# A change to a kernel

A Trainium2 kernel in raw Bass. Each change is traced through the code before it is run; then its result is given, and at the end why.

## The inputs

The reference program's inputs, by name, type and shape:

~~~text
L0_attn_x: float32 [4, 512, 128]
L0_attn_ln_g: float32 [128]
L0_attn_ln_b: float32 [128]
L0_attn_mh_g: float32 [8, 64]
L0_attn_mh_b: float32 [8, 64]
L0_attn_W_up_l: float32 [256, 128]
L0_attn_b_up_l: float32 [256]
L0_attn_W_up_r: float32 [512, 128]
L0_attn_b_up_r: float32 [512]
L0_attn_W_down: float32 [128, 512]
L0_attn_b_down: float32 [128]
L0_attn_conv_w: float32 [4]
L0_attn_conv_b: float32 []
L0_attn_W_skip: float32 [512, 256]
L0_attn_b_skip: float32 [512]
L0_attn_W_i: float32 [8, 256]
L0_attn_b_i: float32 [8]
L0_attn_W_f: float32 [8, 256]
L0_attn_b_f: float32 [8]
L0_attn_W_o: float32 [512, 256]
L0_attn_b_o: float32 [512]
L0_attn_W_q: float32 [512, 256]
L0_attn_b_q: float32 [512]
L0_attn_W_k: float32 [512, 256]
L0_attn_b_k: float32 [512]
L0_attn_W_v: float32 [512, 256]
L0_attn_b_v: float32 [512]
L0_ffn_w_router: float32 [128, 8]
L0_ffn_w1: float32 [8, 128, 512]
L0_ffn_b1: float32 [8, 512]
L0_ffn_w2: float32 [8, 512, 128]
L0_ffn_b2: float32 [8, 128]
~~~

## The kernel

This version passes the check below. Parts that the changes do not touch are left out, as marked.

~~~python
import math
from contextlib import ExitStack
import concourse.bass as bass
from concourse import mybir
F32 = mybir.dt.float32
F32R = mybir.dt.float32r
BF16 = mybir.dt.bfloat16
I32 = mybir.dt.int32
U32 = mybir.dt.uint32
ALU = mybir.AluOpType
ACT = mybir.ActivationFunctionType
AX_X = mybir.AxisListType.X
P = 128
D = 128
NT = 16
NB = 4
NC = 4
S = NC * P
# ... lines 19 to 25 left out
H = 8
HD = 64
HID = H * HD
NP_ = H // 2
# ... lines 30 to 52 left out
    def do(self, ins):
        self.did(ins)
        self.eng.wait_ge(self.sem, self.base + self.n)
# ... lines 56 to 58 left out
        self.before = self.base + self.n
# ... lines 60 to 63 left out
def macaron(nc, x, consts, colpack, rowpack, w_router, w1, w2, b2, wul, wult, wurt, wqt, wkt, wskt, wvt, wot,
# ... lines 65 to 69 left out
    with ExitStack() as ctx:
        def sb(name, shape, dt=F32):
            return ctx.enter_context(nc.sbuf_tensor(name, shape, dt))
# ... lines 73 to 89 left out
        WQH, WKH, WSKH = (sb(name, [P, 2, HID], F32R) for name in ("WQH", "WKH", "WSKH"))
        XCH = sb("XCH", [P, 2, 512], F32R)
        WVH, WOH, WURH, XTH = (sb(name, [P, HID], F32R) for name in ("WVH", "WOH", "WURH", "XTH"))
        WQL, WKL, WSKL = (sb(name, [P, 2, HID], F32R) for name in ("WQL", "WKL", "WSKL"))
# ... lines 94 to 118 left out
        SELQ = sb("SELQ", [P, NC, H * P], BF16)
# ... lines 120 to 146 left out
        MHALF = sb("MHALF", [P, NT])
# ... lines 148 to 164 left out
        F15 = sb("F15", [P, P])
        FL = sb("FL", [P, 2, P])
        AG = sb("AG", [P, 2, P])
        MM = sb("MM", [P, P])
        REST = sb("REST", [P, P])
        MHI, MMID = sb("MHI", [P, P], BF16), sb("MMID", [P, P], BF16)
        M3 = sb("M3", [P, P], BF16)
        ENDS, CARRY = sb("ENDS", [P, 2, NC]), sb("CARRY", [P, 2, NC])
        MIN, MINC = sb("MIN", [P, NC + 1]), sb("MINC", [P, NC])
        PAIR = sb("PAIR", [P, 2])
        GM = sb("GM", [P, 2, NC * NP_])
        IO = sb("IO", [P, 192])
        WHERE = sb("WHERE", [P, 16])
        SELR, DECLQ, HEADS = (sb(name, [P, P]) for name in ("SELR", "DECLQ", "HEADS"))
        CMASK, ROWM, PICK = sb("CMASK", [P, NC]), sb("ROWM", [P, NC * NP_]), sb("PICK", [P, NC, H])
        NMU, BIF = sb("NMU", [P, 2]), sb("BIF", [P, 2])
        AC = sb("AC", [P, NC, H])
        EW = sb("EW", [P, NC, H])
        DEC = sb("DEC", [P, NC, NP_])
        MINB = sb("MINB", [P, NC, NP_])
        E1 = sb("E1", [P, NP_, P])
        QS = sb("QS", [P, NP_, P])
        KW = sb("KW", [P, 2, H, HD])
        VX = sb("VX", [P, 2, H, HD + 1])
        RTH = sb("RTH", [P, HID])
        xn_flat = XN0[:, :, :].rearrange("p t w -> p (t w)")
        OT = xn_flat[:, 0:2 * HID].rearrange("p (i n) -> p i n", i=2)
        GR23 = sb("GR23", [P, 2, HID])
        GR = [xn_flat[:, 2 * HID:3 * HID], xn_flat[:, 3 * HID:4 * HID], GR23[:, 0, :], GR23[:, 1, :]]
        SK = [HT[:, i, :, :].rearrange("p c t -> p (c t)") for i in range(2)] + [SK23[:, i, :] for i in range(2)]
        DT = WVT[:, :, :].rearrange("p i (m t) -> p i m t", t=P)
        PT = WOT[:, :, :].rearrange("p i (m t) -> p i m t", t=P)
        w1r_flat = W1R[:, :, :].rearrange("p i n -> p (i n)")
        H2S = [w1r_flat[:, 0:HID].rearrange("p (h d) -> p h d", h=H),
               YB[:, :, :].rearrange("p j d -> p (j d)").rearrange("p (h d) -> p h d", h=H)]
# ... lines 200 to 206 stand in the diff
        CREDIT = sb("CREDIT", [1, 13])
        x_loaded = [sem(f"x_loaded_{q}") for q in range(4)]
        first_loaded, consts_loaded, cols_loaded = sem("first_loaded"), sem("consts_loaded"), sem("cols_loaded")
        ffn_loaded, attn_loaded = sem("ffn_loaded"), sem("attn_loaded")
        cleared, constants_cast = sem("cleared"), sem("constants_cast")
        counted, picks_ready = sem("counted"), sem("picks_ready")
        bif_scaled, bif_full, carry_ready = sem("bif_scaled"), sem("bif_full"), sem("carry_ready")
        fill_made, out_stored = sem("fill_made"), sem("out_stored")
        slots_filled = [sem(f"slots_filled_{f}") for f in range(2)]
        dve_step, pool_step = sem("dve_step"), sem("pool_step")
        def per_ffn(name):
            return [sem(f"{name}_{f}") for f in range(2)]
        def per_ffn_ring(name, n=RING):
            return [[sem(f"{name}_{f}_{i}") for i in range(n)] for f in range(2)]
        var_ready, rstd_ready, xn_ready = per_ffn("var_ready"), per_ffn("rstd_ready"), per_ffn("xn_ready")
        xt_full, xt_copied, logits_full = per_ffn("xt_full"), per_ffn("xt_copied"), per_ffn("logits_full")
        shifted, exp_ready, onehot_ready = per_ffn("shifted"), per_ffn("exp_ready"), per_ffn("onehot_ready")
        ranks_full, pos_ready, scattered = per_ffn("ranks_full"), per_ffn("pos_ready"), per_ffn("scattered")
        eid_ready, xb_loaded = per_ffn("eid_ready"), per_ffn_ring("xb_loaded")
        xbt_full, xbt_copied, w1_copied = per_ffn("xbt_full"), per_ffn("xbt_copied"), per_ffn("w1_copied")
        idx_copied = per_ffn("idx_copied")
        h_full, relu_act, relu_dve = per_ffn("h_full"), per_ffn("relu_act"), per_ffn("relu_dve")
        y_full, y_ready, y_sent = per_ffn("y_full"), per_ffn("y_ready"), per_ffn_ring("y_sent")
        y_loaded, ffn_done = per_ffn_ring("y_loaded"), per_ffn("ffn_done")
        folds_ready, fold_full, folds_split = sem("folds_ready"), sem("fold_full"), sem("folds_split")
        skip_bias_ready = sem("skip_bias_ready")
        attn_consts = sem("attn_consts")
        w2_loaded, w_high, w_low = sem("w2_loaded"), sem("w_high"), sem("w_low")
        xt_high, xc_high, xc_low = sem("xt_high"), sem("xc_high"), sem("xc_low")
        a_var, a_rstd, z_ready, u_ready = sem("a_var"), sem("a_rstd"), sem("z_ready"), sem("u_ready")
        ubd_ready = sem("ubd_ready")
        pj_full, pj_free = sem("pj_full"), [sem(f"pj_free_{i}") for i in range(2)]
        tr_full, tr_free = sem("tr_full"), sem("tr_free")
        tanh_ready, xc_ready, rows_ready = sem("tanh_ready"), sem("xc_ready"), sem("rows_ready")
        rth_ready, m3_ready = sem("rth_ready"), sem("m3_ready")
        dm_full, dm_free, st_full, pt_ready = sem("dm_full"), sem("dm_free"), sem("st_full"), sem("pt_ready")
        hv_full, hv_read, cs_ready, qs_ready = sem("hv_full"), sem("hv_read"), sem("cs_ready"), sem("qs_ready")
        cen_ready, sq_ready, hvar_ready = sem("cen_ready"), sem("sq_ready"), sem("hvar_ready")
        hn_ready, outg_ready = sem("hn_ready"), sem("outg_ready")
        PJ = bank[0:2]
        TR, DM = bank[2], bank[3]
        SB = bank[4:6]
        NB_ = bank[6:8]
# ... lines 250 to 256 stand in the diff
        def pj_full_at(b, use):
            return pj_full, b * NPJ + PJ_USES.index(use) + 1
        def pj_read_at(b, use):
            return pj_free[pj_bank(use)], b * (NPJ // 2) + PJ_USES.index(use) // 2 + 2
        DM_USES = ["carry", "columns", *(f"{what}{c}" for c in range(NC) for what in ("even", "odd", "state"))]
        NDM = len(DM_USES)
        def dm_full_at(b, use):
            return dm_full, b * NDM + DM_USES.index(use) + 1
        def dm_read_at(b, use):
            return dm_free, b * NDM + DM_USES.index(use) + 2
        def tr_at(b, use):
            return b * NTR + TR_USES.index(use) + 1
        def tr_read_at(b, use):
            return tr_free, tr_at(b, use) + 1
        def tr_full_at(b, use):
            return tr_full, tr_at(b, use)
        block = ctx.enter_context(nc.Block())
        def over_blocks(eng, turn):
            for j in range(RING):
                turn(j, j, 0)
            with eng.Fori(1, NBLK // RING) as n:
                for j in range(RING):
                    turn(RING * n + j, j, n)
            for j in range(NBLK % RING):
                turn(NBLK // RING * RING + j, j, NBLK // RING)
        GROUPS = [[(0, NT // 2), (NT // 2, NT)], [(0, NT - 4), (NT - 4, NT)]]
        TAIL = NBLK // RING * RING
        @block.sync
        def _(sp):
            for q in range(4):
                sp.dma_start(X[:, 4 * q:4 * q + 4, :], x_v[:, 4 * q:4 * q + 4, :]).then_inc(x_loaded[q], 16)
            sp.dma_start(K[:, FIRST:], consts[:, FIRST:KEPT]).then_inc(consts_loaded, 16)
            sp.dma_start(COLS[:, :], colpack).then_inc(cols_loaded, 16)
            sp.dma_start(BROWS[:, :], rowpack[0:NBROW].partition_broadcast(P)).then_inc(cols_loaded, 16)
            sp.dma_start(ROWS[:, :], rowpack[NBROW:NBROW + NROW].partition_broadcast(P)).then_inc(cols_loaded, 16)
# ... lines 292 to 329 left out
        def _(pool):
            g = nc.gpsimd
            step = Steps(pool, pool_step)
            step.did(g.memset(MHALF[:, :], -0.5))
# ... lines 334 to 337 left out
            step.did(count(0, [[0, 1]], 0, 1))
            step.did(count(1, [[-Q, 3]], -Q, 1))
            step.did(count(4, [[8, 3]], 8, 0))
            step.did(count(8, [[2, 4]], 0, 0))
            step.did(count(16, [[0, 4], [1, Q]], 0, 0))
            step.settle()
            count(144, [[1, NC], [0, H]], 0, 0).then_inc(counted, 1)
            step.did(g.memset(FILL, 0.0))
            step.settle()
            def rstd(f, group):
                lo, hi = GROUPS[f][group]
                pool.wait_ge(var_ready[f], group + 1)
                g.tensor_tensor(LNA[:, 5, lo:hi], LNA[:, 4, lo:hi], MHALF[:, lo:hi], ALU.pow).then_inc(rstd_ready[f], 1)
            def token_numbers(f):
                step.do(g.tensor_copy(XN[f][:, :, D], const("token")))
            def ffn(f):
                if f == 0:
                    rstd(0, 0)
                rstd(f, 1)
                if f == 0:
                    pool.wait_ge(consts_loaded, 16)
                    g.tensor_copy(FILL[:, :, D], const("fill")).then_inc(fill_made, 1)
                    g.memset(ZB[:, :, :], 1.0)
                    g.memset(VX[:, :, :, :], 1.0).then_inc(cleared, 1)
                token_numbers(f)
                pool.wait_ge(slots_filled[f], 16)
                pool.wait_ge(pos_ready[f], 1)
                for t in range(NT):
                    g.indirect_dma_start(out=slots[f], out_offset=bass.IndirectOffsetOnAxis(ap=POS[:, t:t + 1], axis=0),
                                         in_=XN[f][:, t, :], in_offset=None).then_inc(scattered[f], 16)
                for k in range(NBLK):
                    j = k % RING
                    pool.wait_ge(y_ready[f], k + 1)
                    g.indirect_dma_start(out=by_token[f],
                                         out_offset=bass.IndirectOffsetOnAxis(ap=IDX[:, j:j + 1], axis=0),
                                         in_=YB[:, j, :], in_offset=None).then_inc(y_sent[f][j], 16)
            def norms(b):
                pool.wait_ge(a_var, b + 1)
                g.tensor_tensor(LA[:, 6:8, :], LA[:, 4:6, :], MHALF[:, 0:8].rearrange("p (i j) -> p i j", i=2),
                                ALU.pow).then_inc(a_rstd, 1)
            def add_bdown(b):
                pool.wait_ge(u_ready, b + 1)
                g.tensor_tensor(UB[:, :, :], UB[:, :, :],
                                row("bdown", D).unsqueeze(1).to_broadcast([P, 4, D]), ALU.add).then_inc(ubd_ready, 1)
            def head_norm(b, c):
# ... lines 383 to 391 stand in the diff
                g.tensor_tensor(H2[:, :, :].rearrange("p h d -> p (h d)"), H2[:, :, :].rearrange("p h d -> p (h d)"),
                                SK[c], ALU.add).then_inc(hn_ready, 1)
            def sequence(b, last):
                if not last:
                    norms(b + 1)
                else:
                    rstd(1, 0)
                head_norm(b, 0)
                if not last:
                    add_bdown(b + 1)
                for c in range(1, NC):
                    head_norm(b, c)
            ffn(0)
            pool.wait_ge(cols_loaded, 48)
            norms(0)
            add_bdown(0)
            with pool.Fori(0, NB - 1) as b:
                step.loop(b, 3 * NC)
                sequence(b, False)
            step.looped(NB - 1)
            sequence(NB - 1, True)
            ffn(1)
        @block.scalar
        def _(act):
            a = nc.scalar
            act.dma_start(K[:, 0:FIRST], consts[:, 0:FIRST]).then_inc(first_loaded, 16)
            act.dma_start(WR[:, :], w_router).then_inc(first_loaded, 16)
            for dst, src in ((WULT[:, :], wult), (WURT[:, :], wurt), (WQT[:, :, :], wqt),
                             (WKT[:, :, :], wkt), (WSKT[:, :, :], wskt), (WVT[:, :, :], wvt), (WOT[:, :, :], wot),
                             (WIFT[:, :, :], wift), (WDT[:, :, :], wdt)):
                act.dma_start(dst, src).then_inc(attn_loaded, 16)
            def xn_channels(f, q):
                act.wait_ge(xt_full[f], q + 1)
                a.activation(XNT[:, q, :], bank[q % 2][:, :], ACT.Copy).then_inc(xt_copied[f], 1)
            def ffn(f):
# ... lines 427 to 430 left out
                if f == 0:
# ... lines 432 to 435 left out
                    a.activation(SELQ[:, :, :].rearrange("p c (h s) -> p (c h) s", h=H),
                                 PICK[:, :, :].rearrange("p c h -> p (c h)").unsqueeze(2).to_broadcast([P, NC * H, P]),
# ... lines 438 to 484 left out
            def head_qk(b, m):
                use = f"q{m}" if m < 4 else f"k{m - 4}"
                act.wait_ge(*pj_full_at(b, use))
                i = pj_bank(use)
                a.activation(QKT[:, m, :], PJ[i][:, :], ACT.Identity, bias=col("bq", m)).then_inc(pj_free[i], 1)
            def head_columns(b):
# ... lines 491 to 493 left out
                a.activation(AC[:, :, :], cols[:, 0, :, 0:H], ACT.Copy)
                a.activation(EW[:, :, :], cols[:, 1, :, 0:H], ACT.Exp)
                a.activation(MINB[:, :, :], per_chunk[:, 1], ACT.Copy)
                a.activation(DEC[:, :, :], per_chunk[:, 0], ACT.Exp).then_inc(dm_free, 1)
                act.wait_ge(*dm_read_at(b, "columns"))
            def take(b, c, what):
                act.wait_ge(*pj_full_at(b, f"{what}{c}"))
                i = pj_bank(f"{what}{c}")
                if what == "v":
                    a.activation(VX[:, c % 2, :, 0:HD], PJ[i][:, :].rearrange("p (h d) -> p h d", h=H), ACT.Copy)\
                        .then_inc(pj_free[i], 1)
                elif what == "o":
                    a.activation(OT[:, c % 2, :], PJ[i][:, :], ACT.Tanh, scale=0.5).then_inc(pj_free[i], 1)
                elif what == "r":
                    a.activation(RTH[:, :], PJ[i][:, :], ACT.Tanh, scale=0.5).then_inc(rth_ready, 1)
                else:
                    a.activation(SK[c], PJ[i][:, :], ACT.Copy).then_inc(pj_free[i], 1)
            def decays(b, c, hf):
                n = b * NC + c
                act.wait_ge(pt_ready, 2 * n + 1)
                act.wait_ge(*dm_full_at(b, f"{('even', 'odd')[hf]}{c}"))
                for m in range(4):
                    h = 2 * m + hf
                    ins = a.activation(DT[:, hf, m, :], DM[:, m * P:(m + 1) * P], ACT.Exp, bias=AC[:, c, h:h + 1])
                ins.then_inc(dm_free, 1)
            def state_decays(b, c):
                n = b * NC + c
                act.wait_ge(qs_ready, n + 1)
                act.wait_ge(*dm_full_at(b, f"state{c}"))
                for m in range(4):
                    ins = a.activation(E1[:, m, :], DM[:, m * P:(m + 1) * P], ACT.Exp, bias=MINB[:, c, m:m + 1])
                ins.then_inc(dm_free, 1)
            def squares(b, c):
                act.wait_ge(cen_ready, b * NC + c + 1)
                a.activation(SQ[:, :, :], H2S[c % 2][:, :, :], ACT.Square).then_inc(sq_ready, 1)
            def out_t(b, c):
                act.wait_ge(*tr_full_at(b, f"o{c}"))
                a.activation(OUTT[:, :, :].rearrange("p m t -> p (m t)"), TR[:, :], ACT.Copy).then_inc(tr_free, 1)
            def chunk(b, c, last):
# ... lines 533 to 538 stand in the diff
                    take(*nxt, "v")
                if c == 3 and not last:
                    round_xc(b + 1)
                decays(b, c, 1)
                if c:
                    squares(b, c - 1)
                if last and c == 3:
                    xn_channels(1, 1)
                if nxt:
                    take(*nxt, "o")
                if c == 3 and not last:
                    head_gates(b + 1)
                state_decays(b, c)
                if nxt:
                    take(*nxt, "r")
                if c < NC - 1:
                    take(*nxt, "s")
                elif last:
# ... lines 557 to 575 stand in the diff
                head_qk(b + 1, 3)
                out_t(b, 2)
                for m in range(4, 8):
                    head_qk(b + 1, m)
                take(b + 1, 0, "s")
                head_columns(b + 1)
                decays(b + 1, 0, 0)
                out_t(b, 3)
            def split_weights():
                act.wait_ge(y_full[0], NBLK)
                act.wait_ge(attn_consts, 1)
                for high, weights in ((WQH, WQT), (WKH, WKT), (WSKH, WSKT)):
                    a.activation(high[:, :, :], weights[:, :, :], ACT.Copy).then_inc(w_high, 1)
            ffn(0)
            split_weights()
            head_in(0)
            head_silu(0)
            take(0, 0, "v")
            take(0, 0, "o")
            round_xc(0)
            head_gates(0)
            take(0, 0, "r")
            for m in range(8):
                head_qk(0, m)
            take(0, 0, "s")
            head_columns(0)
            decays(0, 0, 0)
            with act.Fori(0, NB - 1) as b:
                sequence(b, False)
            sequence(NB - 1, True)
            ffn(1)
        @block.tensor
        def _(pe):
            t_ = nc.tensor
            def mm(o, l, r, start=True, stop=True):
# ... lines 611 to 615 left out
            def xn_channels(f, q):
# ... lines 617 to 619 left out
                elif f == 1:
# ... lines 621 to 631 left out
            def ffn(f):
# ... lines 633 to 643 left out
                if f == 0:
# ... lines 645 to 659 left out
                    for i in range(2):
                        ins = mm(bank[3 - i][:, 2 * P:2 * P + 1], HEADS[32 * i:32 * i + H, :], col("bif", 0, 32 * i, 32 * i + H))
# ... lines 662 to 729 left out
            def head_carry(b):
                pe.wait_ge(carry_ready, b + 1)
                mm(dm_wait(b, "carry")[:, 0:2 * NC], SELR[:, :], ENDS[:, :, :].rearrange("p i c -> p (i c)"))\
                    .then_inc(dm_full, 1)
            def head_qk(b, high, low, name, between=None):
                if name == "q":
                    pe.wait_ge(xc_low, b + 1)
                for m in range(4):
                    if m == 1 and between:
                        between()
                    dst = pj_wait(b, f"{name}{m}")
                    for j in range(2):
                        at = slice(m * P, (m + 1) * P)
                        ins = mm3(dst[:, :], (high[:, j, at], low[:, j, at]), (XCH[:, j, :], XCL[:, j, :]),
                                  j == 0, j == 1)
                    ins.then_inc(pj_full, 1)
# ... lines 746 to 777 left out
            def state_decays(b, c):
                dm_wait(b, f"state{c}")
                for m in range(4):
                    ins = mm(DM[:, m * P:(m + 1) * P], SELQ[:, c, 2 * m * P + HD:2 * m * P + HD + P], M3[:, :])
                ins.then_inc(dm_full, 1)
            def scores(b, c):
                if c == 0:
                    pe.wait_ge(*pj_read_at(b, "k2"))
                    pe.wait_ge(*pj_read_at(b, "k3"))
                for m in range(4):
                    for hf in range(2):
                        rows = slice(hf * HD, (hf + 1) * HD)
# ... lines 790 to 793 left out
            def from_state(b, c):
# ... lines 795 to 801 left out
                for m in range(4):
                    for hf in range(2):
                        rows = slice(hf * HD, (hf + 1) * HD)
                        mm(NB_[hf][:, m * 65:(m + 1) * 65], QS[rows, m, :], CS[rows, m, :], m == 0, False)
            def to_state(b, c):
                pe.wait_ge(*pj_read_at(b, f"v{c}"))
                pe.wait_ge(*tr_read_at(b, f"k{c}"))
                dst = tr_wait(b, f"u{c}")
                for h in range(H):
                    rows = slice((h % 2) * HD, (h % 2 + 1) * HD)
                    ins = mm(dst[rows, (h // 2) * 65:(h // 2 + 1) * 65], KW[:, c % 2, h, :], VX[:, c % 2, h, :])
                ins.then_inc(tr_full, 1)
            def values(b, c):
                pe.wait_ge(*pj_read_at(b, f"v{c}"))
                for hf in range(2):
                    pe.wait_ge(pt_ready, 2 * (b * NC + c) + hf + 2)
                    for m in range(4):
                        ins = mm(NB_[hf][:, m * 65:(m + 1) * 65], PT[:, hf, m, :], VX[:, c % 2, 2 * m + hf, :],
                                 False, True)
                    ins.then_inc(hv_full, 1)
            def transpose_out(b, c):
                pe.wait_ge(outg_ready, b * NC + c + 2)
                dst = tr_wait(b, f"o{c}")
                for m in range(4):
                    ins = t_.transpose(dst[:, m * P:(m + 1) * P], OUT[:, m * P:(m + 1) * P], ident)
                ins.then_inc(tr_full, 1)
            def down_out(b, c):
                dst = tr_wait(b, f"d{c}")
                for m in range(4):
                    ins = mm(dst[:, 0:D], OUTT[:, m, :], WDT[:, m, :], m == 0, m == 3)
                ins.then_inc(tr_full, 1)
            def chunk(b, c, last):
                more = c < NC - 1
                nxt = (b, c + 1) if more else None if last else (b + 1, 0)
                if c:
                    decays(b, c, 0)
                    scores(b, c)
                else:
                    k_tokens(b, 0)
                if last and c == 3:
                    xn_channels(1, 0)
# ... lines 843 to 848 stand in the diff
                    xn_channels(1, 1)
                if more:
                    k_tokens(b, c + 1)
                elif not last:
                    head_gates(b + 1)
                state_decays(b, c)
                if last and c == 3:
                    xn_channels(1, 2)
                if nxt:
                    project(*nxt, "r")
                if more:
# ... lines 860 to 867 stand in the diff
                if c == 2 and not last:
# ... lines 869 to 875 stand in the diff
            def open_sequence(b):
                head_columns(b)
                pe.wait_ge(m3_ready, b + 1)
                decays(b, 0, 0)
                scores(b, 0)
            def sequence(b, last):
# ... lines 882 to 892 stand in the diff
                open_sequence(b + 1)
                transpose_out(b, 3)
                down_out(b, 3)
            ffn(0)
            head_z(0)
            head_x(0)
            project(0, 0, "v")
            project(0, 0, "o")
            head_gates(0)
            project(0, 0, "r")
            pe.wait_ge(w_low, 1)
            head_qk(0, WQH, WQL, "q", lambda: head_carry(0))
            head_qk(0, WKH, WKL, "k")
            project(0, 0, "s")
            open_sequence(0)
            with pe.Fori(0, NB - 1) as b:
                sequence(b, False)
            sequence(NB - 1, True)
            ffn(1)
        @block.vector
        def _(dve):
            v = nc.vector
            step = Steps(dve, dve_step)
            do, did = step.do, step.did
            def bc(ap, shape):
                return ap.unsqueeze(len(ap.shape)).to_broadcast(shape)
            def moments(st, w, n):
                did(v.tensor_tensor(w[:, 0, :], st[:, :, 1], st[:, :, 4], ALU.add))
                did(v.tensor_tensor(w[:, 1, :], st[:, :, 1], st[:, :, 4], ALU.subtract))
                do(v.tensor_tensor(w[:, 2, :], st[:, :, 2], st[:, :, 5], ALU.add))
                did(v.tensor_scalar(w[:, 0, :], w[:, 0, :], 0.5, None, ALU.mult))
                do(v.scalar_tensor_tensor(out=w[:, 1, :], in0=w[:, 1, :], scalar=0.25, in1=w[:, 1, :],
                                          op0=ALU.mult, op1=ALU.mult))
                do(v.scalar_tensor_tensor(out=w[:, 3, :], in0=w[:, 2, :], scalar=1.0 / n, in1=w[:, 1, :],
                                          op0=ALU.mult, op1=ALU.add))
# ... lines 928 to 933 left out
            def layer_moments(f, group):
# ... lines 935 to 939 left out
                step.settle()
# ... lines 941 to 947 left out
            def ffn(f):
# ... lines 949 to 962 left out
                rev = const("rev").unsqueeze(1).to_broadcast([P, NT, NE])
# ... lines 964 to 973 left out
                do(v.tensor_tensor(CMP[:, :, :], bc(INCL[:, :, NT - 1], [P, NE, NT]),
                                   const("thr").unsqueeze(1).to_broadcast([P, NE, NT]), ALU.is_gt))
# ... lines 976 to 988 left out
                do(v.tensor_tensor(BE[:, :, :], bc(const("blk"), [P, 24, NE]),
                                   EB[:, 1, :].unsqueeze(1).to_broadcast([P, 24, NE]), ALU.is_ge))
# ... lines 991 to 1038 left out
                if f == 0:
                    norm_moments(0)
                    scale_norm(0)
                    combine(0, 1)
                    low_xt(0)
                for q in range(2 - f, 4):
                    combine(f, q)
            def gate_masks():
# ... lines 1047 to 1060 left out
                did(v.tensor_scalar(HEADS[:, :].rearrange("p (a h) -> p a h", h=H),
                                    IO[:, 16:24].unsqueeze(1).to_broadcast([P, P // H, H]), where(10), None,
                                    ALU.is_equal))
                did(v.tensor_scalar(CMASK[:, :], IO[:, 144:144 + NC * H:H], where(4), None, ALU.is_equal))
# ... lines 1065 to 1070 left out
                step.settle()
                heads = IO[:, 16:24].unsqueeze(1).to_broadcast([P, NC, H])
                do(v.tensor_scalar(PICK[:, :, :], heads, where(10), where(0), ALU.is_equal, ALU.mult))
                v.scalar_tensor_tensor(out=PICK[:, :, :].rearrange("p c h -> p (c h)"), in0=IO[:, 144:144 + NC * H],
# ... lines 1075 to 1077 left out
                pairs = IO[:, 16:20].unsqueeze(1).to_broadcast([P, NC, NP_])
                do(v.tensor_scalar(rowm, pairs, where(11), where(1), ALU.is_equal, ALU.mult))
                did(v.tensor_tensor(rowm, rowm, bc(CMASK[:, :], [P, NC, NP_]), ALU.mult))
                did(v.tensor_scalar(DECLQ[:, :].rearrange("p (o e) -> p o e", o=2),
                                    bc(IO[:, 16:18], [P, 2, HD]), where(15), None, ALU.is_equal))
                step.settle()
            def attn_setup():
# ... lines 1085 to 1100 left out
                do(v.tensor_tensor(BSH[:, :, :], COLS[:, COL["bshift"]:COL["bshift"] + 8]
                                   .rearrange("p (j m) -> p j m", j=2),
                                   row("cw", 4).unsqueeze(1).to_broadcast([P, 2, 4]), ALU.mult))
                do(v.tensor_reduce(HBX[:, :], BSH[:, :, :], AX_X, ALU.add))
                did(v.tensor_scalar(HBX[:, :], HBX[:, :], row("cb", 1), 0.5, ALU.add, ALU.mult))
                did(v.tensor_scalar(WKT[:, :, :], WKT[:, :, :], HD ** -0.5, None, ALU.mult))
                did(v.tensor_scalar(COLS[:, COL["bk"]:COL["bk"] + 4], COLS[:, COL["bk"]:COL["bk"] + 4],
                                    HD ** -0.5, None, ALU.mult))
                did(v.tensor_scalar(WDT[:, :, :], WDT[:, :, :], 0.5, None, ALU.mult))
                v.tensor_scalar(col("bif"), col("bif"), 1.0 / CAP, None, ALU.mult).then_inc(bif_scaled, 1)
                for j in range(2):
                    for w in range(2):
                        did(v.tensor_copy(WIF4[:, j, w, :].rearrange("p (i h) -> p i h", h=H),
                                          WIFT[:, j, 32 * w:32 * w + H].unsqueeze(1).to_broadcast([P, COPIES, H])))
# ... lines 1115 to 1129 left out
                step.settle()
# ... lines 1131 to 1134 left out
                step.settle()
                v.memset(MIN[:, :], 0.0).then_inc(attn_consts, 1)
                dve.wait_ge(attn_consts, 1)
            def norm_moments(b):
                for j in range(4):
                    did(v.bn_stats(SA[:, j, :], X[:, bass.ds(b * 4 + j, 1), :].rearrange("p a d -> p (a d)")))
                step.settle()
# ... lines 1142 to 1146 left out
            def scale_norm(b):
                dve.wait_ge(a_rstd, b + 1)
                v.tensor_tensor(ZB[:, :, 1:], UB[:, :, 1:], bc(LA[:, 7, :], [P, 4, D - 1]), ALU.mult).then_inc(z_ready, 1)
                dve.wait_ge(z_ready, b + 1)
                v.tensor_tensor(UB[:, :, :], UB[:, :, :], bc(LA[:, 6, :], [P, 4, D]), ALU.mult).then_inc(u_ready, 1)
# ... lines 1152 to 1155 left out
            def low_weights():
                for i, (low, weights, high) in enumerate(((WQL, WQT, WQH), (WKL, WKT, WKH), (WSKL, WSKT, WSKH))):
                    dve.wait_ge(w_high, i + 5)
                    did(v.tensor_tensor(low[:, :, :], weights[:, :, :], high[:, :, :].bitcast(F32), ALU.subtract))
                step.settle()
                v.memset(CREDIT[:, 0:1], 0.0).then_inc(w_low, 1)
            def low_xt(b):
                dve.wait_ge(xt_high, b + 1)
                v.tensor_tensor(XTL[:, :], PJ[0][:, :], XTH[:, :].bitcast(F32), ALU.subtract).then_inc(pj_free[0], 1)
            def low_xc(b):
                dve.wait_ge(xc_high, b + 1)
                dve.wait_ge(*pj_full_at(b, "gates"))
                v.tensor_tensor(XCL[:, :, :], XC[:, :, :], XCH[:, :, :].bitcast(F32), ALU.subtract).then_inc(xc_low, 1)
            def silu(b):
                dve.wait_ge(tanh_ready, b + 1)
                v.scalar_tensor_tensor(out=XC[:, :, :], in0=TH, scalar=1.0, in1=YH,
                                       op0=ALU.add, op1=ALU.mult).then_inc(xc_ready, 1)
            def reset_state():
                did(v.memset(CS[:, :, 0:HD], 0.0))
                v.memset(CS[:, :, HD:HD + 1], 1.0).then_inc(cs_ready, 1)
            def gate_scans(b):
# ... lines 1177 to 1182 left out
                v.tensor_tensor(ENDS[:, :, :], bc(FL[:, :, P - 1], [P, 2, NC]),
                                CMASK[:, :].unsqueeze(1).to_broadcast([P, 2, NC]), ALU.mult).then_inc(carry_ready, 1)
            def gate_rows(b):
# ... lines 1186 to 1195 left out
                step.settle()
                v.tensor_tensor(GM[:, :, :], bc(PAIR[:, :], [P, 2, NC * NP_]),
                                ROWM[:, :].unsqueeze(1).to_broadcast([P, 2, NC * NP_]), ALU.mult).then_inc(rows_ready, 1)
# ... lines 1199 to 1204 left out
            def take_k(b, c):
# ... lines 1206 to 1208 left out
                v.tensor_tensor(KW[:, c % 2, :, :], TR[:, :].rearrange("p (h d) -> p h d", h=H),
                                bc(EW[:, c, :], [P, H, HD]), ALU.mult).then_inc(tr_free, 1)
# ... lines 1211 to 1215 left out
            def weigh(b, c, hf):
                n = b * NC + c
                dve.wait_ge(st_full, 2 * n + hf + 1)
                dve.wait_ge(*dm_read_at(b, f"{('even', 'odd')[hf]}{c}"))
                v.tensor_tensor(PT[:, hf, :, :].rearrange("p m t -> p (m t)"), SB[hf][:, :],
                                DT[:, hf, :, :].rearrange("p m t -> p (m t)"), ALU.mult).then_inc(pt_ready, 1)
            def scale_q(b, c):
                n = b * NC + c
                dve.wait_ge(*dm_read_at(b, f"state{c}"))
                v.tensor_tensor(QS[:, :, :], QT[:, :, c * P:(c + 1) * P], E1[:, :, :], ALU.mult).then_inc(qs_ready, 1)
            def new_state(b, c):
                dve.wait_ge(*tr_full_at(b, f"u{c}"))
                if c == 0:
                    dve.wait_ge(cs_ready, b + 1)
                do(v.tensor_tensor(CS[:, :, :], CS[:, :, :], bc(DEC[:, c, :], [P, NP_, HD + 1]), ALU.mult))
                v.tensor_tensor(CS[:, :, :], CS[:, :, :], TR[:, 0:260].rearrange("p (m d) -> p m d", m=4),
                                ALU.add).then_inc(tr_free, 1)
                dve.wait_ge(*tr_read_at(b, f"u{c}"))
            def divide(b, c):
                n = b * NC + c
                H2 = H2S[c % 2]
                sums = [NB_[hf][:, 0:260].rearrange("p (m d) -> p m d", m=4) for hf in range(2)]
                h2 = H2[:, :, :].rearrange("p (m two) d -> p two m d", two=2)
                for hf in range(2):
                    dve.wait_ge(hv_full, 2 * n + hf + 1)
                    did(v.tensor_scalar(DN[:, 0, hf, :], sums[hf][:, :, HD], 1.0, 2.0, ALU.max, ALU.mult))
                step.settle()
                do(v.reciprocal(DN[:, 1, :, :], DN[:, 0, :, :]))
                did(v.tensor_tensor(h2[:, 0], sums[0][:, :, 0:HD], bc(DN[:, 1, 0, :], [P, NP_, HD]), ALU.mult))
                step.settle()
                v.tensor_tensor(h2[:, 1], sums[1][:, :, 0:HD], bc(DN[:, 1, 1, :], [P, NP_, HD]), ALU.mult)\
                 .then_inc(hv_read, 1)
                dve.wait_ge(hv_read, n + 2)
            def centre(b, c):
                H2 = H2S[c % 2]
                dve.wait_ge(*pj_read_at(b, f"o{c}"))
                flat = H2[:, :, :].rearrange("p h d -> p (h d)")
                do(v.scalar_tensor_tensor(out=flat, in0=OT[:, c % 2, :], scalar=1.0, in1=flat,
                                          op0=ALU.add, op1=ALU.mult))
                do(v.tensor_reduce(HS[:, 0, :], H2[:, :, :], AX_X, ALU.add))
                do(v.tensor_scalar(HS[:, 0, :], HS[:, 0, :], 1.0 / HD, None, ALU.mult))
                v.tensor_tensor(H2[:, :, :], H2[:, :, :], bc(HS[:, 0, :], [P, H, HD]), ALU.subtract)\
                 .then_inc(cen_ready, 1)
# ... lines 1259 to 1265 stand in the diff
                dve.wait_ge(*pj_read_at(b, f"r{c}"))
                if c:
                    dve.wait_ge(*tr_full_at(b, f"o{c - 1}"))
                v.tensor_tensor(OUT[:, :], H2[:, :, :].rearrange("p h d -> p (h d)"), GR[c], ALU.mult)\
                 .then_inc(outg_ready, 1)
            def update_x(b, c):
                dve.wait_ge(*tr_full_at(b, f"d{c}"))
                t = X[:, bass.ds(b * 4 + c, 1), :].rearrange("p a d -> p (a d)")
                v.tensor_tensor(t, t, TR[:, 0:D], ALU.add).then_inc(tr_free, 1)
            def chunk(b, c, last):
# ... lines 1276 to 1325 stand in the diff
                gate(b, 3)
                if not last:
                    add_u(b + 1)
                    weigh(b + 1, 0, 0)
                update_x(b, 3)
            ffn(0)
            add_u(0)
            reset_state()
            silu(0)
            low_xc(0)
            gate_scans(0)
            take_r(0, 0)
            gate_rows(0)
            weigh(0, 0, 0)
            PER = 62
            with dve.Fori(0, NB - 1) as b:
                step.loop(b, PER)
                sequence(b, False)
            step.looped(NB - 1)
            sequence(NB - 1, True)
            dve.wait_ge(*tr_read_at(NB - 1, "d3"))
            ffn(1)
def _shape_constants(np):
    k = np.zeros((P, NCONST), np.float32)
    def put(name, a):
        at, w = CONST[name]
        k[:a.shape[0], at:at + w] = a
    p, c = np.arange(P)[:, None], np.arange(P)[None, :]
    put("ident", np.eye(P))
    put("tri", p < c)
    put("ones", np.ones((P, P)))
    put("mask", np.tile(np.where(p <= c, 0.0, NEG), (1, 4)))
    for part in range(3):
        k[32 * part:32 * part + H, CONST["sel"][0]:CONST["sel"][0] + H * P] = -np.repeat(np.eye(H), P, axis=1)
    put("decl", (np.arange(H)[:, None] % 2) == (np.arange(P)[None, :] >= HD))
    put("decr", (np.arange(H)[:, None] // 2) == np.arange(NP_)[None, :])
# ... lines 1362 to 1369 left out
def kernel(**inputs):
# ... lines 1371 to 1386 left out
    cols[0:H, COL["bif"]], cols[32:32 + H, COL["bif"]] = a["b_i"], a["b_f"]
# ... lines 1388 to 1390 left out
    gates[:, :, 0:H], gates[:, :, 32:32 + H] = kmajor(a["W_i"]), kmajor(a["W_f"])
# ... lines 1392 to 1409 left out
~~~

## The check

Each version is built for the chip and then run in the instruction-level simulator with its race detector on. The run must end, and the outputs must be finite and agree with the reference within bounds. A version can fail by a data race, a semaphore race, a deadlock, NaN or inf, wrong values, a read of memory that it has not written, or a refusal by the build. The simulator fills memory that was never written with NaN and refuses most reads of bytes that still belong to an earlier tile. The race detector takes semaphore waits and drains, with what follows from them, as order. Queue order serves between TensorE's matmuls and transposes, except in the row-tile case below; on another engine it does not order a compute instruction's write after an earlier compute instruction's read, whatever the distance. It also counts as data races, when nothing orders them, two engines on one PSUM bank and 32-partition quadrant, reads included; two matmuls from different row tiles of one tiling mode into one bank and quadrant; and two Pool instructions in which different Q7 cores both read or both write the same 16 partitions, the cores being counted from each operand's start partition. A wait on an engine's compute instruction covers its earlier compute instructions. Most reads of SBUF or PSUM bytes last written under another tensor's name are refused, padding included.

## Change 1, to the kernel above

~~~diff
--- before.py
+++ after.py
@@ -200,7 +200,7 @@
         SQ = w1r_flat[:, HID:2 * HID].rearrange("p (h d) -> p h d", h=H)
         CS = sb("CS", [P, NP_, HD + 1])
         DN = sb("DN", [P, 2, 2, NP_])
-        HS = sb("HS", [P, 4, H])
+        HS = sb("HS", [P, 6, H])
         OUT = sb("OUT", [P, HID])
         B2R = OUT[:, :].rearrange("p (j d) -> p j d", j=RING)
         OUTT = sb("OUTT", [P, FC, P])
@@ -250,7 +250,7 @@
         PJ_USES = ["z", "x0", "x1", "v0", "o0", "gates", "r0", "q0", "q1", "q2", "q3", "k0", "k1", "k2", "k3", "s0",
                    *(f"{what}{c}" for c in range(1, NC) for what in "vors")]
         NPJ = len(PJ_USES)
-        TR_USES = ["k0", "k1", "u0", "k2", "u1", "k3", "o0", "u2", "d0", "o1", "d1", "o2", "d2", "o3", "d3"]
+        TR_USES = ["k0", "k1", "u0", "k2", "u1", "k3", "u2", "o0", "d0", "o1", "d1", "o2", "d2", "o3", "d3"]
         NTR = len(TR_USES)
         def pj_bank(use):
             return PJ_USES.index(use) % 2
@@ -383,9 +383,9 @@
                 n = b * NC + c
                 H2 = H2S[c % 2]
                 pool.wait_ge(hvar_ready, n + 1)
-                step.do(g.tensor_tensor(HS[:, 3, :], HS[:, 2, :], MHALF[:, 0:H], ALU.pow))
+                step.do(g.tensor_tensor(HS[:, 3 + c % 2 * 2, :], HS[:, 2 + c % 2 * 2, :], MHALF[:, 0:H], ALU.pow))
                 step.do(g.tensor_tensor(H2[:, :, :], H2[:, :, :],
-                                        HS[:, 3, :].unsqueeze(2).to_broadcast([P, H, HD]), ALU.mult))
+                                        HS[:, 3 + c % 2 * 2, :].unsqueeze(2).to_broadcast([P, H, HD]), ALU.mult))
                 step.do(g.tensor_tensor(H2[:, :, :], H2[:, :, :],
                                         row("mhg", HID).rearrange("p (h d) -> p h d", h=H), ALU.mult))
                 pool.wait_ge(*pj_read_at(b, f"s{c}"))
@@ -533,6 +533,8 @@
                 nxt = (b, c + 1) if c < NC - 1 else None if last else (b + 1, 0)
                 if c:
                     decays(b, c, 0)
+                if c == 3:
+                    out_t(b, 0)
                 if last and c == 3:
                     xn_channels(1, 0)
                 if nxt:
@@ -557,19 +559,18 @@
                     xn_channels(1, 2)
                 if c == 2 and not last:
                     head_in(b + 1)
-                if c >= 2:
-                    out_t(b, c - 2)
-                if c == 2 and not last:
                     head_silu(b + 1)
             def sequence(b, last):
                 for c in range(NC):
                     chunk(b, c, last)
                 if last:
+                    out_t(b, 1)
+                    squares(b, 3)
                     out_t(b, 2)
-                    squares(b, 3)
                     out_t(b, 3)
                     return
                 head_qk(b + 1, 0)
+                out_t(b, 1)
                 head_qk(b + 1, 1)
                 squares(b, 3)
                 head_qk(b + 1, 2)
@@ -843,6 +844,8 @@
                 if nxt:
                     project(*nxt, "v")
                 decays(b, c, 1)
+                if c == 3:
+                    down_out(b, 0)
                 if nxt:
                     project(*nxt, "o")
                 if last and c == 3:
@@ -860,8 +863,6 @@
                     project(b, c + 1, "s")
                 if c == 2 and not last:
                     head_z(b + 1)
-                if c >= 2:
-                    transpose_out(b, c - 2)
                 from_state(b, c)
                 if more:
                     to_state(b, c)
@@ -869,7 +870,7 @@
                     head_x(b + 1)
                 values(b, c)
                 if c >= 2:
-                    down_out(b, c - 2)
+                    transpose_out(b, c - 2)
                 if last and c == 3:
                     for q in range(3):
                         logits(1, q)
@@ -882,11 +883,15 @@
                 for c in range(NC):
                     chunk(b, c, last)
                 if last:
+                    down_out(b, 1)
                     for c in (2, 3):
                         transpose_out(b, c)
                         down_out(b, c)
                     return
-                head_qk(b + 1, WQH, WQL, "q", lambda: head_carry(b + 1))
+                def after_first():
+                    down_out(b, 1)
+                    head_carry(b + 1)
+                head_qk(b + 1, WQH, WQL, "q", after_first)
                 transpose_out(b, 2)
                 head_qk(b + 1, WKH, WKL, "k", lambda: down_out(b, 2))
                 project(b + 1, 0, "s")
@@ -1259,7 +1264,7 @@
             def variance(b, c):
                 dve.wait_ge(sq_ready, b * NC + c + 1)
                 do(v.tensor_reduce(HS[:, 1, :], SQ[:, :, :], AX_X, ALU.add))
-                v.tensor_scalar(HS[:, 2, :], HS[:, 1, :], 1.0 / HD, 1e-6, ALU.mult, ALU.add).then_inc(hvar_ready, 1)
+                v.tensor_scalar(HS[:, 2 + c % 2 * 2, :], HS[:, 1, :], 1.0 / HD, 1e-6, ALU.mult, ALU.add).then_inc(hvar_ready, 1)
             def gate(b, c):
                 H2 = H2S[c % 2]
                 dve.wait_ge(hn_ready, b * NC + c + 2)
@@ -1276,50 +1281,51 @@
                 more = c < NC - 1
                 if c:
                     divide(b, c - 1)
+                    weigh(b, c, 0)
+                    if c == 3 and not last:
+                        silu(b + 1)
+                    centre(b, c - 1)
                     if c == 3:
                         update_x(b, 0)
-                        if not last:
-                            silu(b + 1)
-                    centre(b, c - 1)
-                    weigh(b, c, 0)
                 else:
                     take_k(b, 0)
                 if more:
                     take_k(b, c + 1)
-                if c >= 2:
-                    gate(b, c - 2)
                 weigh(b, c, 1)
-                if c == 1 and not last:
-                    scale_norm(b + 1)
-                if c:
-                    variance(b, c - 1)
                 scale_q(b, c)
                 if more:
                     take_r(b, c + 1)
+                elif not last:
+                    low_xc(b + 1)
+                if c:
+                    variance(b, c - 1)
                 if c == 0 and not last:
                     norm_moments(b + 1)
+                if c == 1 and not last:
+                    scale_norm(b + 1)
+                if c == 2 and not last:
+                    low_xt(b + 1)
+                if c >= 2:
+                    gate(b, c - 2)
                 if last and c == 0:
                     layer_moments(1, 0)
                 if last and c == 2:
                     layer_norm(1, 0)
-                if c == 2 and not last:
-                    low_xt(b + 1)
                 if more:
                     new_state(b, c)
-                if c == 3 and not last:
-                    low_xc(b + 1)
+                elif not last:
                     gate_scans(b + 1)
                     take_r(b + 1, 0)
             def sequence(b, last):
                 for c in range(NC):
                     chunk(b, c, last)
                 divide(b, 3)
-                update_x(b, 1)
                 centre(b, 3)
                 gate(b, 2)
                 if not last:
                     reset_state()
                 variance(b, 3)
+                update_x(b, 1)
                 if not last:
                     gate_rows(b + 1)
                 update_x(b, 2)
~~~

### Trace

1. Hunks in order.
- `HS` grows from 4 to 6 rows of 8 fp32, 64 bytes more per partition.
- `TR_USES` swaps `o0` and `u2` (TR, bank 2; `tr_full`, `tr_free`).
- Pool `head_norm`: `HS` rows 2/3 for even c, 4/5 for odd c.
- ACT: `out_t(b,0)` goes to chunk 3 after `decays(b,3,0)`; `head_silu` directly follows `head_in`; `out_t(b,1)` goes after `head_qk(b+1,0)`, or to the last tail.
- PE: `down_out(b,0)` in chunk 3 after `decays(b,3,1)`; transposes 0 and 1 after `values`; `down_out(b,1)` inside the q projection, or in the tail.
- DVE: `variance` uses the alternating row; `weigh(c,0)` precedes `centre`; `update_x`, `gate`, `variance`, `low_xt`, `scale_norm` and `low_xc` move.

2. Does the PE issue order match `TR_USES`? Chunk 0 gives k0, k1, u0. Chunk 1 gives k2, u1. Chunk 2 gives k3, then `to_state` u2, then `transpose_out(b,0)` o0. Chunk 3 gives d0, o1. The q projection calls `after_first` at m=1 for d1, then come o2, d2 (k at m=1), o3, d3. With `last`: d1, o2, d2, o3, d3. The list reads "k3, u2, o0, d0, o1, d1, o2, d2, o3, d3": 15 of 15 agree.

3. Do the readers free TR in that order? For b=0, k3 is use 6, u2 is 7, o0 is 8, d0 is 9. `new_state(2)` waits `tr_full` 7 and raises `tr_free` to 8 with the initial credit. `out_t(0)` waits 8 and raises it to 9, `update_x(0)` to 10. `tr_read_at` is `tr_at + 1`, so these values match. Every increment follows a PE write, and each such write follows the previous read, through `tr_wait`, whose body is left out but is unchanged. ACT and DVE increments therefore cannot overtake one another. At b=2 all values shift by 30 and the relation holds.

4. Can chunk 2 lock? DVE runs `low_xt(b+1)`, `gate(b,0)`, `new_state(b,2)`. `low_xt` needs ACT `head_in`, behind `take` s3. `take` o3 follows `squares(b,1)`, which needs `centre(b,1)`, earlier on DVE. The z bank is bank 0, last used by r3, and `take_r(b,3)` precedes `low_xt`. `gate(b,0)` needs Pool `head_norm(b,0)`, whose `hvar_ready` came in chunk 1. PE o0 waits for both `gate(b,0)` and `new_state(b,2)`, and neither of these waits for o0: `gate` with c=0 skips its `tr_full` wait. Closed.

5. Can chunk 3 lock? `update_x(b,0)` blocks DVE until d0. PE d0 sits after `decays(b,3,1)`, needing ACT `decays(b,3,0)`, and waits for `out_t(b,0)`, the next ACT instruction. v0 of the next sequence uses bank 1 after x0, read by `head_silu` in chunk 2. None of those needs a DVE instruction after `update_x(b,0)`: `weigh(b,3,1)` is needed only by `values(b,3)`, later on PE. `silu(b+1)`, needed by `round_xc`, precedes `update_x`. Closed.

6. Rest of chunk 3. `low_xc(b+1)` waits `xc_high` and the gates projection. PE reaches gates after the o projection, whose bank 0 was freed at x1. ACT `state_decays(b,3)` serves `scale_q(b,3)` after `head_gates`. `variance(b,2)` needs `squares(b,2)`, after `centre(b,2)`. `gate(b,1)` waits o0, issued in chunk 2. PE o1 then waits for d0's read and `gate(b,1)`. Closed.

7. The tail, not last. PE q0 needs `xc_low`; ACT copies q0, then `out_t(b,1)`; PE d1 follows at m=1, then `head_carry`, whose `carry_ready` came in chunk 3. q1 uses bank 0 after r0, read by `take_r(b+1,0)`. ACT copies q1 and runs `squares(b,3)`; DVE passes `variance(b,3)` and reads d1 in `update_x(b,1)`. PE o2 follows q3 and needs `gate(b,2)`, which waited only for o1. In the last sequence ACT runs out_t(1), squares(3), out_t(2), out_t(3), against PE d1, o2, d2, o3, d3. Closed.

8. Is the `HS` reuse ordered? `variance(2)` writes row 2, last read by Pool in `head_norm(0)`; `gate(0)` in chunk 2 waited `hn_ready` for it. `variance(3)` writes row 4 after `gate(1)`. For the next sequence, `gate(2)` and `gate(3)` precede `variance(0)` and `variance(1)`. Pool rows 3 and 5 lie inside `step.do`, so their reads are waited for before the next write. Row 1 has the `do` calls in `centre` between its read and its next write. Each row is written before its read. Counts stay at `PER = 62` and `3 * NC`, since no `did` or `do` is added.

9. H2 halves. `divide(b,2)` rewrites half 0 after `gate(b,0)` read it on DVE; by the check, queue order on DVE does not order a compute instruction's write after an earlier compute instruction's read. The `do` in `new_state(b,2)` comes after that gate and covers it. `divide(b,3)` rewrites half 1 after `gate(b,1)`; even in the last sequence, "do(v.reciprocal(DN[:, 1, :, :]" completes before the first `h2` write and covers the gate.

10. Other reuse moved by the reordering.
- PT: `weigh(b,c,0)` still follows `divide(b,c-1)`, which waits both `hv_full` values.
- OT: `take` o follows `squares(b,c-1)`, hence `centre(b,c-1)`.
- SQ: `squares(c)` needs `centre(c)`, a chunk after the waited reduction in `variance(c-1)`.
- OUT: `gate(1)` waits o0, `gate(2)` o1; `gate(0)` follows d3, issued after o3. "MATMULs start and complete in program order" in the Trainium skill's PSUM page, so d3 covers o3.
- OUTT: `out_t(1)` waits o1, issued after d0; PE d0 waits ACT's increment for o0.
- GR0: `take_r(b+1,0)` follows `gate(b,1)`, which waited o0 and so `gate(b,0)`.
- QKT: q0 waits `xc_low`, still after `scale_q(b,3)`.
- SK0: its rewrite follows `out_t(b,0)` on ACT, which depends through o0 and `gate(0)` on Pool's read.

11. Does the last chunk lose order where `down_out(b,1)` used to stand before `logits(1,q)`? It gave PE a wait behind ACT `state_decays`. The logits come after `transpose_out(b,1)`, which waits for `gate(b,1)`; on DVE that gate follows `scale_q(b,3)` and its wait for ACT's `state_decays`, so that wait still puts PE behind `state_decays`. The logits' bank is in left-out lines. TR was already live there with d1, so an o1 left in it is no new exposure for that bank.

12. `head_silu` without `out_t(b,0)` in front no longer implies that `gate(b,0)` is done. `TH` and `YH` are defined in left-out lines; nothing printed ties them to H2, OUT or GR. `silu` still waits `tanh_ready`.

13. Operands stay legal: `HS` slices are fp32 in SBUF, from partition 0. TR's readers remain ACT and DVE, serialized as in step 3.

14. No fault stands. The riskiest new access is PE's o0 write into TR right after u2, closed by `tr_wait(b, "o0")` against the `tr_free` increment in `new_state`; next is the blocking `update_x(b,0)` in chunk 3, closed by `out_t(b,0)` directly after `decays(b,3,0)`. Residual doubt lies in the unseen aliases and the bodies of `tr_wait` and `from_state`. The forecast is a pass.

Verdict before the run: it passes the check (chance of passing: 86 in 100).

### Result

The version passed the check.

## Why change 1 passed

A near version failed with a data race:

~~~text
RaceCondition: Single-core race (core 0)
WRITE(HS) without proper synchronization with prior op READ(HS) which is Pool instruction #62, but this WRITE is only synchronized with Pool instructions through #61.
Prior Instruction I-423 :  PL TensorTensor wait:S[hvar_ready]>=R[Pool_tmp_420] out=[dt.float32@HS_set+24:[[32, 128], [1, 8]]] in=[dt.float32@HS_set+16:[[32, 128], [1, 8]], dt.float32@MHALF_set:[[16, 128], [1, 8]]] op=AluOpType.pow  update:S[pool_step]++1
[cut]
~~~

From that version to this one:

~~~diff
--- before.py
+++ after.py
@@ -201,5 +201,5 @@
         CS = sb("CS", [P, NP_, HD + 1])
         DN = sb("DN", [P, 2, 2, NP_])
-        HS = sb("HS", [P, 4, H])
+        HS = sb("HS", [P, 6, H])
         OUT = sb("OUT", [P, HID])
         B2R = OUT[:, :].rearrange("p (j d) -> p j d", j=RING)
@@ -384,7 +384,7 @@
                 H2 = H2S[c % 2]
                 pool.wait_ge(hvar_ready, n + 1)
-                step.do(g.tensor_tensor(HS[:, 3, :], HS[:, 2, :], MHALF[:, 0:H], ALU.pow))
+                step.do(g.tensor_tensor(HS[:, 3 + c % 2 * 2, :], HS[:, 2 + c % 2 * 2, :], MHALF[:, 0:H], ALU.pow))
                 step.do(g.tensor_tensor(H2[:, :, :], H2[:, :, :],
-                                        HS[:, 3, :].unsqueeze(2).to_broadcast([P, H, HD]), ALU.mult))
+                                        HS[:, 3 + c % 2 * 2, :].unsqueeze(2).to_broadcast([P, H, HD]), ALU.mult))
                 step.do(g.tensor_tensor(H2[:, :, :], H2[:, :, :],
                                         row("mhg", HID).rearrange("p (h d) -> p h d", h=H), ALU.mult))
@@ -1265,5 +1265,5 @@
                 dve.wait_ge(sq_ready, b * NC + c + 1)
                 do(v.tensor_reduce(HS[:, 1, :], SQ[:, :, :], AX_X, ALU.add))
-                v.tensor_scalar(HS[:, 2, :], HS[:, 1, :], 1.0 / HD, 1e-6, ALU.mult, ALU.add).then_inc(hvar_ready, 1)
+                v.tensor_scalar(HS[:, 2 + c % 2 * 2, :], HS[:, 1, :], 1.0 / HD, 1e-6, ALU.mult, ALU.add).then_inc(hvar_ready, 1)
             def gate(b, c):
                 H2 = H2S[c % 2]
~~~

The weak place is the new DVE order. In the kernel before the change, `gate(b, c - 2)` stood before `variance(b, c - 1)`, so its `dve.wait_ge(hn_ready, b * NC + c + 2)` covered Pool's read of the single variance row. Now `variance` comes first. In chunk 2 `variance(b, 1)` can run while Pool's `head_norm(b, 0)` still has its pow to do.

The near version kept row 2 for every chunk. Its message names that pow: it reads `HS_set+16`, row 2 at 8 elements a row, and writes +24. The write was synchronized only through Pool #61, one short of #62. The writing instruction is cut from the message, but the only printed line of the near version that writes row 2 is the `v.tensor_scalar` into `HS[:, 2, :]` in `variance`.

Here `HS[:, 2 + c % 2 * 2, :]` alternates rows 2 and 4. `variance(b, 2)` in chunk 3 reuses row 2 after `gate(b, 0)` in chunk 2. `variance(b, 3)` reuses row 4 after `gate(b, 1)`. The next sequence's `variance` 0 and 1 follow `gate(b, 2)` and `gate(b, 3)`.

The deciding rule, from the stated check and the message, is that a write must be ordered by a wait after an earlier read on another engine. The architecture page of the Trainium skill also calls unsynchronized concurrent access to the same memory a real hazard.

On a chip. No chip run of this version is shown, and a pass in the simulator leaves that open.

The trace in hindsight. The forecast was right. Step 8 decided it: each row's reuse follows a `gate` that waited `hn_ready` for the earlier reader. It did not say that one row would race.

Two side claims are false. Step 5, "is needed only by `values(b,3)`": ACT's `decays(b + 1, 0, 0)` also needs `weigh(b,3,1)`, through `act.wait_ge(pt_ready, 2 * n + 1)` with its initial credit. Step 7, "which waited only for o1": `gate(b, 2)` also waits `hn_ready` and `pj_read_at(b, "r2")`. Neither adds a cycle.

Steps 3, 11, 12 and 14 lean on left-out lines: the body of `tr_wait`, the logits' bank, the `TH` and `YH` aliases, `from_state`. The pass settles those doubts for the simulator.

To carry over. When a reordering moves a DVE write ahead of the `gate` whose wait covered another engine's read of the same buffer, find the wait that now covers that read, or check that alternating rows put the reuse behind an earlier `gate`, also across the sequence boundary.
